# A change to a kernel

A Trainium2 kernel in raw Bass. Each change is traced through the code before it is run; then its result is given, and at the end why.

## The inputs

The reference program's inputs, by name, type and shape:

~~~text
x: float32 [6250, 256]
src: int32 [100000]
dst: int32 [100000]
edge_weight: float32 [100000]
L0_gnn_W: float32 [256, 256]
L0_gnn_b: float32 [256]
L0_mix_Wq: float32 [256, 256]
L0_mix_Wkv: float32 [512, 256]
L0_mix_Wproj: float32 [256, 256]
L0_mix_bproj: float32 [256]
L0_ffn_Wg: float32 [8, 256]
L0_ffn_bg: float32 [8]
L0_ffn_W1: float32 [8, 1024, 256]
L0_ffn_b1: float32 [8, 1024]
L0_ffn_W2: float32 [8, 256, 1024]
L0_ffn_b2: float32 [8, 256]
~~~

## The kernel

This version passes the check below. Parts that the changes do not touch are left out, as marked.

~~~python
import numpy as np
import concourse.bass as bass
from concourse import mybir
from contextlib import ExitStack
F32, F16, I32, U32, U16 = (mybir.dt.float32, mybir.dt.float16, mybir.dt.int32, mybir.dt.uint32, mybir.dt.uint16)
ALU = mybir.AluOpType
ACT = mybir.ActivationFunctionType
AX = mybir.AxisListType
P = 128
N, D = 6250, 256
NT = -(-N // P)
TAIL = N - (NT - 1) * P
NP = NT * P
E = 100000
EF = E // P
ER = E - EF * P
GT, NG = 28, 28
EC = GT * NG
RUN, SC, PC = 8, 32, 4
KG, RPT = SC // RUN, P // RUN
# ... lines 21 to 26 stand in the diff
NE, H, TOP = 8, 1024, 2
MT = (TOP * N + NE * (P - 1)) // P
HB = H // P
DH = D // P
HEAD = 32
EPS = 1e-5
DEN_MIN = 1e-6
MISC = 3888
REC = 2440
CH = DH * NE * H // 1024
ROW = 2 * D + 2 * NE
class Arena:
    def __init__(self, t, cols):
        self.t, self.at, self.cols = t, 0, cols
    def take(self, n, dt=F32):
        words = n if dt in (F32, I32, U32) else -(-n // 2)
        words += words % 2
        a = self.t[:, self.at:self.at + words]
        self.at += words
        assert self.at <= self.cols, (self.at, self.cols)
        return (a if dt == F32 else a.bitcast(dt))[:, 0:n]
class Core:
    pass
def part_of(at, n):
    return slice(at, at + n) if isinstance(at, int) else bass.ds(at, n)
def matrix(a, n, m):
    return a.rearrange("p (n m) -> p n m", n=n, m=m)
class Chain:
    def __init__(self, e, sem):
        self.e, self.sem, self.n, self.k = e, sem, 0, 0
    def enter(self, i, per):
        self.before = self.n + self.k
# ... lines 59 to 62 left out
    def add(self, ins):
        self.k += 1
        ins.then_inc(self.sem, 1)
    def sync(self):
        self.e.wait_ge(self.sem, self.n + self.k)
    def link(self, ins):
        self.add(ins)
        self.sync()
def build(nc, A, out):
    ctx = ExitStack()
    with ctx:
        c = Core()
        c.sem = nc.alloc_semaphore
# ... lines 76 to 78 left out
        c.rec = sb("rec", REC, I32)
        c.pos = sb("pos", ET, I32)
        c.misc = sb("misc", MISC)
        k = Arena(sb("consts", 656), 656)
        c.ident = k.take(P)
        c.ident16 = k.take(P, F16)
        c.before = k.take(P, F16)
        c.column = k.take(P)
        c.idx = [k.take(UG, I32) for _ in range(3)]
# ... lines 88 to 93 left out
        ps = ctx.enter_context(nc.psum_tensor("ps", [P, 8 * 512], F32))
        c.bank = [ps[:, 512 * i:512 * i + 512] for i in range(8)]
        c.wide = [ps[:, 1024 * i:1024 * i + 1024] for i in range(4)]
        wide16 = c.big[:, :].bitcast(F16)
        c.w1 = [wide16[:, part * 16384:(part + 1) * 16384] for part in range(2)]
        c.w2 = wide16[:, 32768:65536]
        c.w2_parts = c.w2.rearrange("p (n a d) -> p n a d", a=2, d=D)
        c.acc3 = matrix(c.acc[:, :], NT, D)
        dram = lambda name, shape, dt=F32: nc.dram_tensor(name, shape, dt).ap()
        c.rec_d = dram("rec_d", (ET * RPT + NG * KG * P, RUN * PC), F16)
        c.blk_d = dram("blk_d", (1, ET), I32)
        c.z_d = dram("z_d", (NP, 2 * D), F16)
        c.xT_d = dram("xT_d", (NP, D))
        c.out = out
# ... lines 108 to 113 stand in the diff
        route(nc, c, A)
        experts(nc, c, A)
class Turn:
    def __init__(self, j, u, more=True):
        self.j, self.u, self.i, self.more = j, u, j * 4 + u, more
        self.fresh = isinstance(j, int) and j == 0
    def next(self):
        return Turn(self.j + self.u // 3, (self.u + 1) % 4)
def rank(nc, c, A):
    big, misc, rec = Arena(c.big, 32768), Arena(c.misc, MISC), Arena(c.rec, REC)
    rec.t = c.rec[:, :].bitcast(F32)
    hots = big.take(NT * EC, F16)
# ... lines 126 to 133 left out
    blk_i = big.take(EC, I32)
    int1, int2, int3 = (a.bitcast(I32) for a in (mask, upto, base))
# ... lines 136 to 139 left out
    runs_i = big.take(2 * NG, I32)
    inreal, tiles_f, end = (big.take(2) for _ in range(3))
    tiles_i = big.take(2, I32)
    dd16 = matrix(big.take(2 * NG, F16), NG, 2)
    few = big.take(2, F16)
    ring = Arena(c.big, 32768)
    slot_hot = [matrix(ring.take(P * GT, F16), P, GT) for _ in range(2)]
    col_hot = [matrix(ring.take(SC * GT, F16), GT, SC) for _ in range(2)]
    prod = [ring.take(PC * SC * GT, F16).rearrange("p (n k c) -> p n k c", k=PC, c=SC) for _ in range(2)]
    pieces = ring.take(PC * EC * 2, F16).rearrange("p (k n a) -> p k n a", k=PC, a=2)
    cleared = -(-ring.at // (EC // 2))
    masks = [ring.take(SC * GT, U16) for _ in range(2)]
    assert ring.at <= NT * EC // 2 and cleared < NT
    pairs = pieces.bitcast(I32)[:, :, :, 0]
    prod32 = [p.bitcast(I32) for p in prod]
    tile_no = rec.take(ET)
    started = rec.take(ET, F16)
    blk_row = rec.take(ET, I32)
    numbers = big.at
    src, dst, wgt = (big.take(EC, I32) for _ in range(3))
    zeros = big.take(P * PC // 2)
    ones_row = big.take(P)
    most2, clamp, s_f, both = (big.take(4) for _ in range(4))
    bits = big.take(2, I32)
    nos = Arena(c.big, numbers + 3 * EC)
    nos.at = numbers
    slot_no = matrix(nos.take(P * GT, F16), P, GT)
    col_no = nos.take(SC, F16)
    kconst, shifted = misc.take(NG * KG), misc.take(NG * KG)
    slot16, col16 = (misc.take(EC, F16) for _ in range(2))
    to = misc.take(NG * KG, I32)
    what = [misc.take(SC * PC, F16) for _ in range(4)]
    st = matrix(misc.take(NT * 6), NT, 6)
    var, std = misc.take(NT), misc.take(NT)
    wz = matrix(misc.take(DH * D), DH, D)
    xn = [misc.take(D) for _ in range(2)]
    zo = [misc.take(2 * D, F16) for _ in range(2)]
    xT = [matrix(misc.take(D), DH, P) for _ in range(2)]
    counts, row = c.wide[0], c.wide[1]
    prefix = [c.wide[u] for u in (1, 2, 0)]
    firsts, begins, diffs = c.bank[4][:, 0:NG], c.bank[4][:, 64:65], c.bank[4][:, 128:128 + NG]
    sort_ps = [c.bank[u][:, 0:PC * SC] for u in range(2)]
    tr_ps = [c.bank[4 + u][:, 0:D] for u in range(2)]
    z_ps = [c.bank[6 + u][:, 0:D] for u in range(2)]
    dest_at = matrix(c.bank[6][:, 0:2 * NG * KG], NG * KG, 2)
    Z = NT // (NG // 4)
    SHARE = ((0, 1), (2, 3), (4, 5), (6,))
    def passed(e, sem, s, m):
        if not (s.fresh and m < 2):
            e.wait_ge(sem, s.j * Z + (m if m == 0 else m - 1))
# ... lines 190 to 194 left out
    S = lambda name: c.sem("rank_" + name)
    s_src, s_load, s_x, s_wz, s_blank, s_out, s_spread = map(S, ("src", "load", "x", "wz", "blank", "out", "spread"))
    s_sum = [S("sum0"), S("sum1")]
    s_pick, s_sums, s_mean, s_started = map(S, ("pick", "sums", "mean", "started"))
    s_preset, s_x0, s_zero, s_g, s_c, s_k, s_cast = map(S, ("preset", "x0", "zero", "gpsimd", "vector", "consts", "cast"))
    s_hot, s_cnt, s_runs, s_sta, s_end, s_row, s_blkrow, s_delta, s_diff, s_base = map(S, (
        "hot", "counts", "runs", "starts", "end", "row", "blkrow", "delta", "diff", "base"))
    s_pre, s_pos, s_ind, s_dest, s_to, s_int, s_piece = map(S, ("prefix", "pos", "ind", "dest", "to", "ints", "pieces"))
    s_var, s_std, s_norm, s_xn, s_tr, s_xt, s_z, s_zh, s_zo = map(S, ("var", "std", "norm", "xn", "tr", "xt", "z", "zhigh", "zo"))
    s_max, s_mt, s_mr, s_mb, s_scale, s_whi, s_wlo = map(S, ("max", "most_t", "most_r", "most_b", "scale", "whigh", "wlow"))
    s_zs, s_xs = [S("zstore0"), S("zstore1")], [S("xstore0"), S("xstore1")]
    s_col, s_mask, s_hots, s_prod, s_sorted, s_what = map(S, ("colhot", "colmask", "slothot", "prod", "sorted", "what"))
    s_sc = [S(f"scatter{u}") for u in range(4)]
    cols = [(0, 512), (512, EC)]
    inputs = ((src, A["src"]), (dst, A["dst"]), (wgt, A["edge_weight"].bitcast(I32)))
# ... lines 210 to 214 left out
    with nc.Block(no_gpsimd_drain=True) as block:
        @block.sync
        def _(e):
            for n, (t, a) in enumerate(inputs):
                sem = s_load if n else s_src
                e.dma_start(t[:, 0:EF], a[0:EF * P].rearrange("(p t) -> p t", p=P)).then_inc(sem, 16)
                if n == 0:
                    e.wait_ge(s_preset, 3)
                e.dma_start(t[0:ER, EF:EF + 1], a[EF * P:E].rearrange("(p t) -> p t", t=1)).then_inc(sem, 16)
            e.wait_ge(s_x0, 1)
            e.dma_start(c.acc3[:, 0:last, :], A["x"][0:last * P, :].rearrange("(t p) d -> p t d", p=P)).then_inc(s_x, 16)
            e.dma_start(c.acc3[0:TAIL, last, :], A["x"][last * P:N, :]).then_inc(s_x, 16)
            e.dma_start(wz, A["gnn_wT"]).then_inc(s_wz, 16)
            e.wait_ge(s_spread, 1)
            blank = zeros.bitcast(F16)
            for t in range(0, ET, P):
                k = min(P, ET - t)
                e.dma_start(c.rec_d[t * RPT:(t + k) * RPT, :].rearrange("(t s) w -> t (s w)", s=RPT),
                            blank[0:k, :]).then_inc(s_blank, 16)
            e.wait_ge(s_blkrow, 1)
            e.dma_start(c.blk_d, blk_row[0:1, :]).then_inc(s_out, 16)
            def store(s):
                for m in SHARE[s.u]:
                    e.wait_ge(s_xt, s.j * Z + m + 1)
                    e.dma_start(c.xT_d[bass.ds((s.j * Z + m) * P, P), :].rearrange("p (h n) -> p h n", h=DH),
                                xT[m % 2]).then_inc(s_xs[m % 2], 16)
                for m in SHARE[s.u]:
                    e.wait_ge(s_zo, s.j * Z + m + 1)
                    e.dma_start(c.z_d[bass.ds((s.j * Z + m) * P, P), :], zo[m % 2]).then_inc(s_zs[m % 2], 16)
            for i in range(NG):
                store(Turn(i // 4, i % 4, i < NG - 1))
            e.wait_ge(s_out, 16)
            for sems in (s_zs, s_xs):
                e.wait_ge(sems[0], 16 * (NT // Z * 4))
                e.wait_ge(sems[1], 16 * (NT // Z * 3))
        @block.gpsimd
        def _(e):
# ... lines 252 to 257 left out
            e.iota(zeros.bitcast(F16).rearrange("p (n k) -> p n k", k=PC)[:, :, 0], pattern=[[NP // 4 // P, P]], base=0,
# ... lines 259 to 263 left out
            g.add(e.memset(few, 1.0))
            g.add(e.memset(inreal, 1.0))
            g.add(e.memset(c.valid, 1.0))
            iota(dummies, [[KR, NG]], base=ET * RPT)
# ... lines 268 to 271 left out
            select(few, few, ALU.is_gt, NT - 1, [[0, 2]], -1)
# ... lines 273 to 277 left out
            iota(tile_no, [[1, ET]])
# ... lines 279 to 297 left out
            e.wait_ge(s_blank, 16 * -(-ET // P))
            e.wait_ge(s_to, 1)
            def scatter(s):
                e.wait_ge(s_what, s.i + 1)
                for n in range(KG):
                    k = s.i * KG + n
                    e.indirect_dma_start(out=c.rec_d, out_offset=bass.IndirectOffsetOnAxis(ap=to[:, k:k + 1], axis=0),
                                         in_=what[s.u][:, n * RUN * PC:(n + 1) * RUN * PC],
                                         in_offset=None).then_inc(s_sc[s.u], 16)
# ... lines 307 to 310 left out
        @block.vector
        def _(e):
# ... lines 313 to 325 left out
            v.link(e.tensor_scalar(blk_i, src, 7, None, ALU.logical_shift_right))
# ... lines 327 to 329 left out
            e.wait_ge(s_load, 64)
# ... lines 331 to 334 left out
            e.tensor_copy(c.ident16, c.ident).then_inc(s_cast, 1)
            e.tensor_copy(c.before, before_f).then_inc(s_cast, 1)
            e.wait_ge(s_mt, 1)
            v.link(e.tensor_reduce(clamp[0:2, 0:1], c.bank[7][0:2, 0:P], AX.X, ALU.max))
            v.link(e.tensor_scalar(clamp[0:2, 0:1], clamp[0:2, 0:1], 2.0 ** -60, 2.0 ** 60, ALU.max, ALU.min))
            v.link(e.tensor_scalar(bits[0:2, 0:1], clamp[0:2, 0:1].bitcast(I32), 0x7F800000, None, ALU.bitwise_and))
            v.add(e.tensor_scalar(s_f[0:2, 0:1].bitcast(I32), bits[0:2, 0:1], -1.0, (254.0 + GAIN) * 2 ** 23, ALU.mult, ALU.add))
            v.link(e.tensor_scalar(s_f[0:2, 1:2].bitcast(I32), bits[0:2, 0:1], GAIN * 2 ** 23, None, ALU.subtract))
# ... lines 343 to 345 left out
            v.add(e.tensor_copy(c.gscale, c.bank[7][:, 256:258]))
            v.link(e.tensor_copy(both, c.bank[7][:, 256:260]))
# ... lines 348 to 351 left out
            v.link(e.tensor_scalar(runs_i[:, NG:2 * NG], runs_i[:, 0:NG], 3, None, ALU.logical_shift_right))
            v.link(e.tensor_copy(fresh_runs, runs_i[:, NG:2 * NG]))
            v.link(e.tensor_tensor_scan(runs_before, ones, fresh_runs, 0.0, ALU.mult, ALU.add))
            v.link(e.tensor_scalar(tiles_i[:, 0:1], runs_before[:, NG - 1:NG], RPT - 1.0, None, ALU.add))
            v.link(e.tensor_scalar(tiles_i[:, 1:2], tiles_i[:, 0:1], 4, None, ALU.logical_shift_right))
# ... lines 357 to 364 left out
            v.link(e.tensor_scalar(end[:, 1:2], begins, float(RPT), None, ALU.mult))
# ... lines 366 to 394 left out
            def whole(n):
# ... lines 396 to 402 left out
                elif n == 2:
                    e.wait_ge(s_int, 1)
                    e.tensor_scalar(blk_i, dst, 2, None, ALU.logical_shift_right).then_inc(s_int, 1)
# ... lines 406 to 409 left out
            for b in range(NT):
                e.wait_ge(s_pre, b + 1)
                e.copy_predicated(place, onehot[:, b, :].bitcast(U16), prefix[b % 3][:, 0:EC]).then_inc(s_pos, 1)
# ... lines 413 to 419 left out
            e.tensor_tensor(to, dest_at[:, :, 1], shifted, ALU.add).then_inc(s_to, 1)
# ... lines 421 to 424 left out
            v.add(e.tensor_scalar(blk_i, int1, 10, None, ALU.logical_shift_right))
            v.add(e.tensor_scalar(int2, int1, RUN - 1, None, ALU.bitwise_and))
            v.link(e.tensor_scalar(int3, int1, 3, P - 1, ALU.logical_shift_right, ALU.bitwise_and))
            v.add(e.scalar_tensor_tensor(out=col16, in0=blk_i, scalar=float(RUN), in1=int2, op0=ALU.mult, op1=ALU.add))
            v.link(e.tensor_copy(slot16, int3))
            def column(s):
                across = lambda a: a.rearrange("p (n a) -> p n a", a=1)
                e.tensor_tensor(col_hot[s.u % 2], one(col_no).to_broadcast([P, GT, SC]),
                                across(col16[:, part_of(s.i * GT, GT)]).to_broadcast([P, GT, SC]), ALU.is_equal).then_inc(s_col, 1)
            def hot(s):
# ... lines 435 to 437 left out
                edges = part_of(s.i * GT, GT)
                e.tensor_tensor(slot_hot[u], slot_no, one(slot16[:, edges]).to_broadcast([P, P, GT]), ALU.is_equal).then_inc(s_hots, 1)
                e.wait_ge(s_mask, s.i + 1)
                e.tensor_tensor(prod32[u], masks[u].bitcast(I32).rearrange("p (n k c) -> p n k c", n=GT, k=1).to_broadcast([P, GT, PC, SC // 2]),
                                pairs[:, :, edges].rearrange("p k (n c) -> p n k c", c=1).to_broadcast([P, GT, PC, SC // 2]),
# ... lines 443 to 452 left out
        @block.scalar
        def _(e):
            e.wait_ge(s_k, 2)
            e.copy(pick1, c.ident[:, 0:NT].rearrange("p (t a) -> p t a", a=1).to_broadcast([P, NT, P])).then_inc(s_pick, 1)
            e.wait_ge(s_x, 32)
            junk = [matrix(a, 1, D) for a in xn] + [xT[0].rearrange("p h n -> p (h n)").rearrange("p (a d) -> p a d", a=1)]
            def total(sem, n):
                e.wait_ge(s_mean if n else s_x, 1 if n else 32)
                e.nop().then_inc(sem, 2)
                with e.Fori(0, NT // 7) as i:
                    for u in range(7):
                        at = bass.ds(i * 7 + u, 1)
                        to = junk[2 if u == 6 else u % 2]
                        e.wait_ge(sem, i * 7 + u + 1)
                        if n == 0:
                            l = e.activation(to, c.acc3[:, at, :], ACT.Copy, accum_out=st[:, at, 0])
                        else:
                            l = e.activation(to, c.acc3[:, at, :], ACT.Square, bias=c.mean[:, at], accum_out=st[:, at, 1])
                        l.then_inc(sem, 1)
                e.wait_ge(sem, NT + 2)
# ... lines 473 to 479 left out
            e.copy(pieces[:, 0, :, :], twice(blk_i)).then_inc(s_piece, 1)
# ... lines 481 to 483 left out
            def norm(s, m):
                passed(e, s_tr, s, m)
                at = s.j * Z + m
                e.activation(xn[m % 2], c.acc3[:, part_of(at, 1), :], ACT.Identity, bias=c.nbias[:, part_of(at, 1)],
                             scale=c.rstd[:, part_of(at, 1)]).then_inc(s_xn, 1)
            def turned(s, m):
                e.wait_ge(s_tr, s.j * Z + m + 1)
                passed(e, s_z, s, m)
                stored(e, s_xs, s, m)
                e.copy(xT[m % 2], matrix(tr_ps[m % 2], DH, P)).then_inc(s_xt, 1)
# ... lines 494 to 504 left out
            e.wait_ge(s_row, 1)
            e.activation(blk_row[0:1, :], row[0:1, 0:ET], ACT.Copy, scale=float(D)).then_inc(s_blkrow, 1)
            mask(Turn(0, 0))
            def evict(s):
# ... lines 509 to 511 left out
                e.copy(what[s.u].rearrange("p (c k) -> p c k", k=PC),
                       matrix(sort_ps[s.u % 2], PC, SC).rearrange("p k c -> p c k")).then_inc(s_what, 1)
            def sorting(s):
                for m in SHARE[s.u]:
                    turned(s, m)
# ... lines 517 to 526 left out
        @block.tensor
        def _(e):
# ... lines 529 to 541 left out
            e.transpose(c.bank[7][0:2, 0:P], most2[:, 0:2], c.ident).then_inc(s_mt, 1)
            e.wait_ge(s_mr, 1)
            e.matmul(c.bank[7][:, 256:260], ones_row[0:2, :], both[0:2, :], start=True, stop=True).then_inc(s_mb, 1)
# ... lines 545 to 585 left out
            e.matmul(row[0:1, 0:512], few[:, 0:1], started[:, 0:512], start=True, stop=True)
            e.matmul(row[0:1, 512:ET], few[:, 0:1], started[:, 512:ET], start=True, stop=True).then_inc(s_row, 1)
            e.wait_ge(s_to, 1)
            def gather(s):
# ... lines 590 to 594 left out
                for n in range(GT):
                    l = e.matmul(matrix(sort_ps[u], PC, SC), slot_hot[u][:, :, n], prod[u][:, n, :, :],
# ... lines 597 to 623 left out
            chain.enter(j - 1, 2 * per)
        for u in range(2):
            body(Step(j, u))
    if chain:
        chain.leave(steps // 2 - 1)
    body(Step(steps // 2, 0, False))
def edges(c):
    return matrix(c.rec[:, 0:2 * ET].bitcast(F16), ET, 4)
def collect(nc, c):
    misc = Arena(c.big, 32768)
    TR = -(-ET // P)
    loaded = [misc.take(P * PC, F16) for _ in range(TR)]
# ... lines 636 to 642 stand in the diff
        def _(e):
# ... lines 644 to 660 stand in the diff
            e.copy(q_i, parts[1]).then_inc(s_q, 1)
            for k in (2, 3):
                e.wait_ge(s_tr, k + 1)
                e.copy(marks[:, :, k], parts[k]).then_inc(s_w, 1)
# ... lines 665 to 670 stand in the diff
            e.wait_ge(s_tr, 2)
            v.add(e.scalar_tensor_tensor(out=marks.bitcast(U16)[:, :, 0], in0=parts[0], scalar=4.0, in1=dst_i,
                                         op0=ALU.mult, op1=ALU.add))
            v.add(e.tensor_copy(marks[:, :, 1], q_i))
            e.wait_ge(s_w, 2)
            v.sync()
def graph(nc, c, A):
# ... lines 678 to 684 stand in the diff
    marks = edges(c)
    CW, CN = 512, 32
    big = Arena(c.big, CN * CW)
    raw1 = c.big[:, CN * CW:2 * CN * CW]
    staged = [raw1[:, (CN - 4 + u) * CW:(CN - 3 + u) * CW] for u in range(4)]
    staged_last = [c.rec[:, u * CW:(u + 1) * CW].bitcast(F32) for u in (0, 1, 2, 0)]
    raw2 = [big.take(CW) for _ in range(4)]
    wq, wk, wv, wp = (matrix(big.take(DH * D), DH, D) for _ in range(4))
    xT = [matrix(big.take(D), DH, P) for _ in range(4)]
    turned = [big.take(D) for _ in range(2)]
    ex = [big.take(D) for _ in range(2)]
# ... lines 696 to 703 left out
    most2, clamp, s_f, both = (big.take(4) for _ in range(4))
    bits = big.take(2, I32)
    flat = {k: A[k].rearrange("p a b -> p (a b)") for k in ("w1T", "w2T")}
    turns, LOOPS, B0, PACE = ET // UG, ET // (2 * UG), 13, 7
    tiles_of = lambda at: min(2 * UG, ETM - at * 2 * UG)
    assert UG < tiles_of(LOOPS - 1) and ETM % 2 == 0
# ... lines 710 to 712 left out
    assert FB >= NT + 3 and SCALED + 3 <= FB + AB and split_at[1] + 2 * CN <= ETM
    def chunk_at(n):
        for layer in range(2):
            if 0 <= n - split_at[layer] < 2 * CN:
                return layer, (n - split_at[layer]) // 2, (n - split_at[layer]) % 2
        return None, 0, 0
    out_ps = [c.bank[k // 2][:, k % 2 * D:k % 2 * D + D] for k in range(BG)]
    ctx_ps, tr_ps = matrix(c.bank[3][:, 0:DH * (P + 1)], DH, P + 1), c.bank[3][:, 0:D]
    k_ps, q_ps = [c.bank[4 + u][:, 0:D] for u in range(2)], [matrix(c.bank[4 + u][:, 0:D], DH, P) for u in range(2)]
    v_ps, pj_ps = [c.bank[6 + u][:, 0:D] for u in range(2)], c.bank[7][:, 0:D]
    nd_ps = matrix(c.bank[6][:, 0:DH * (P + 4)], DH, P + 4)
# ... lines 724 to 730 stand in the diff
        "k", "k_relu", "k_exp", "kf", "vz", "vo", "vend", "ctx", "sums"))
    s_q, s_qr, s_qe, s_qf = map(S, ("q", "q_relu", "q_exp", "qf"))
    s_nd, s_den, s_inv, s_at, s_tr, s_aT, s_pj, s_mix = map(S, ("nd", "den", "inverse", "at", "tr", "aT", "pj", "mix"))
    s_raw1, s_raw2, s_red = [S(f"raw1_{k}") for k in range(4)], [S(f"raw2_{k}") for k in range(4)], S("reduced")
    s_staged, s_last = [S(f"staged{k}") for k in range(4)], [S(f"last{k}") for k in range(3)]
    s_bmax, s_mt, s_mr, s_mb, s_scale, s_hi, s_lo = map(S, ("most", "most_t", "most_r", "most_b", "scale", "hi", "lo"))
    idx = c.idx
    first = lambda q: isinstance(q, int) and q == 0
    def live(s):
        return not isinstance(s, int) or 0 <= s < NT
    def wait(e, sem, n):
        if not (isinstance(n, int) and n <= 0):
            e.wait_ge(sem, n)
    def weight(layer, n, m):
        if layer == 0:
            return c.w1[n][:, part_of(m * CW, CW)]
        return c.w2_parts[:, part_of(m * (CW // D), CW // D), n, :]
    def unsplit(layer, m):
        if layer == 0:
            return raw1[:, part_of(m * CW, CW)]
        return matrix(staged_last[m - CN + 4] if m >= CN - 4 else staged[m % 4], CW // D, D)
    with nc.Block(no_gpsimd_drain=True) as block:
        @block.sync
        def _(e):
# ... lines 755 to 758 left out
            def block_of_x(s, u):
                e.dma_start(xT[u], c.xT_d[part_of(s * P, P), :].rearrange("p (h n) -> p h n", h=DH)).then_inc(s_x[u], 16)
            def w1_chunk(m, u, free):
                if free:
                    e.wait_ge(s_red, m - 3)
                e.dma_start(raw1[:, part_of(m * CW, CW)], flat["w1T"][:, part_of(m * CW, CW)]).then_inc(s_raw1[u], 16)
            def w2_chunk(m, u):
                e.wait_ge(s_red, CN + m - 3)
                e.dma_start(raw2[u], flat["w2T"][:, part_of(m * CW, CW)]).then_inc(s_raw2[u], 16)
# ... lines 768 to 802 left out
            def stage(m, to, sem):
                e.dma_start(to, flat["w2T"][:, part_of(m * CW, CW)]).then_inc(sem, 16)
            e.wait_ge(s_lo, CN)
            for u in range(4):
                stage(u, staged[u], s_staged[u])
            with e.Fori(1, CN // 4 - 1) as j:
                for u in range(4):
                    e.wait_ge(s_lo, j * 4 + u + (CN - 3))
                    stage(j * 4 + u, staged[u], s_staged[u])
            e.wait_ge(s_near, 3 * CW // 2 // UG)
            for u in range(4):
                if u == 3:
# ... lines 815 to 823 stand in the diff
                                     in_offset=bass.IndirectOffsetOnAxis(ap=idx[u][:, k:k + 1], axis=0)).then_inc(s_row[k], 16)
        @block.gpsimd
        def _(e):
            for q in range(turns - 1):
                gather(e, q, q % 3)
            gather(e, turns - 1, (turns - 1) % 3, tiles_of(LOOPS - 1) - UG)
        @block.scalar
        def _(e):
            def fetch(q):
# ... lines 833 to 839 stand in the diff
                wait(e, s_same, n + 1)
                k, q = (t - HG) % UG, j * 2 + (t - HG) // UG
                wait(e, s_mm[k], q + 1)
                for half in range(2):
                    e.activation(hot[t % HG][:, half, :], same[t % OG], ACT.Copy,
                                 scale=near[n // UG % 3][:, t % UG, 1 + half:2 + half]).then_inc(s_hot, 1)
            def features(h, k, s):
                u = 1 - h % 2
                if k == 2 and live(s - 1):
                    e.wait_ge(s_k, s)
                    e.activation(turned[u], k_ps[u], ACT.Relu, scale=-1.0).then_inc(s_kr, 1)
                if k == 3 and live(s - 1):
                    e.wait_ge(s_kr, s)
                    wait(e, s_kf, s - 2)
                    e.activation(ex[u], turned[u], ACT.Exp, scale=-1.0).then_inc(s_ke, 1)
                if k == 4 and live(s - 1):
# ... lines 856 to 858 left out
                    if isinstance(s, int) and s == NT:
                        for m in range(DH):
                            e.copy(o[:, m, P:P + 1], c.valid).then_inc(s_vend, 1)
                        e.activation(o[:, :, 0:P], matrix(v_ps[u], DH, P), ACT.Copy, scale=c.valid).then_inc(s_vo, 1)
                    else:
                        e.copy(o[:, :, 0:P], matrix(v_ps[u], DH, P)).then_inc(s_vo, 1)
            def attention(h, k, b):
                u = 1 - h % 2
                flat_q = lambda a: a.rearrange("p a b -> p (a b)")
                if k == 2 and live(b - 1):
                    e.wait_ge(s_q, b)
                    e.activation(turned[u], flat_q(q_ps[u]), ACT.Relu, scale=-1.0).then_inc(s_qr, 1)
                if k == 3 and live(b - 1):
# ... lines 872 to 876 left out
                    e.activation(ex[u], turned[u], ACT.Exp, scale=-1.0).then_inc(s_qe, 1)
                if k == 5 and live(b - 5):
                    e.wait_ge(s_tr, b - 4)
                    wait(e, s_pj, b - 6)
                    e.copy(aT[(b - 5) % 2], matrix(tr_ps, DH, P)).then_inc(s_aT, 1)
# ... lines 882 to 893 left out
            def turn(j, at):
                for t in range(tiles_of(at)):
                    n = j * 2 * UG + t
# ... lines 897 to 904 left out
                    if t % UG == 6:
                        if j * 2 + t // UG + 2 < turns:
                            fetch(j * 2 + t // UG + 2)
# ... lines 908 to 913 left out
        def compare(e, j, t):
            wait(e, s_hot, 2 * (j * (2 * UG) + t - OG + 1))
            e.tensor_scalar(same[t % OG], c.column16, near[(j * 2 + t // UG) % 3][:, t % UG, 0:1], None, ALU.is_equal).then_inc(s_same, 1)
        @block.vector
        def _(e):
# ... lines 919 to 960 left out
            def add_bias(s):
                rows_of = c.acc3[:, part_of(s, 1), :]
# ... lines 963 to 966 left out
            def add_mix(b):
                e.wait_ge(s_pj, b + 1)
                rows_of = c.acc3[:, part_of(b, 1), :]
                e.tensor_tensor(rows_of, rows_of, pj_ps.rearrange("p (a d) -> p a d", a=1), ALU.add).then_inc(s_mix, 1)
                e.wait_ge(s_mix, b + 1)
            def most_of(m, k):
                if k == 4:
                    h = m % 4
                    if m < CN:
                        e.wait_ge(s_raw1[h], 16 * (m // 4 + 1))
                        part = raw1[:, part_of(m * CW, CW)]
# ... lines 978 to 980 left out
                    e.tensor_reduce(most[:, part_of(m, 1)], part, AX.X, ALU.max, apply_absolute_value=True).then_inc(s_red, 1)
            def scales(h, k):
# ... lines 983 to 989 left out
                if k == 5 and h == 2:
# ... lines 991 to 993 left out
                    v.link(e.tensor_scalar(bits[0:2, 0:1], clamp[0:2, 0:1].bitcast(I32), 0x7F800000, None, ALU.bitwise_and))
                    v.add(e.tensor_scalar(s_f[0:2, 0:1].bitcast(I32), bits[0:2, 0:1], -1.0, 257.0 * 2 ** 23, ALU.mult, ALU.add))
                    v.link(e.tensor_scalar(s_f[0:2, 1:2].bitcast(I32), bits[0:2, 0:1], 3.0 * 2 ** 23, None, ALU.subtract))
# ... lines 997 to 1008 left out
            def turn(j, at):
                _, starts = nc.values_load_multi_w_load_instructions(
                    c.pos[0:1, part_of(j * (2 * UG), 2 * UG)], engines=[mybir.EngineType.DVE], min_val=0, max_val=(NT - 1) * D,
                    skip_runtime_bounds_check_because="a count of at most NT - 1 ends, times D")
                for t in range(tiles_of(at)):
                    q, k, n = j * 2 + t // UG, t % UG, t + LEAD
                    s, x = divmod(j * 2 * UG + t, PACE)
                    h, b = s % 4, s - FB
                    layer, m, u = chunk_at(j * 2 * UG + t)
                    if n == UG or n == 2 * UG and at < LOOPS - 1:
                        e.wait_ge(s_near, j * 2 + n // UG + 1)
# ... lines 1020 to 1031 left out
                    rows_of = c.acc[:, bass.ds(starts[t], D)]
                    if k:
                        e.wait_ge(s_add[k - 1], q + 1)
                    elif not first(q):
                        e.wait_ge(s_add[UG - 1], q)
# ... lines 1037 to 1040 left out
                    if t % 2 == 0:
                        e.wait_ge(s_mm[k + 1], q + 1)
                    e.scalar_tensor_tensor(out=rows_of, in0=out_ps[t % BG], scalar=c.gain, in1=rows_of,
                                           op0=ALU.mult, op1=ALU.add).then_inc(s_add[k], 1)
# ... lines 1045 to 1051 left out
        @block.tensor
        def _(e):
# ... lines 1054 to 1115 left out
            def product(j, t):
                q, k = j * 2 + t // UG, t % UG
                e.wait_ge(s_hot, 2 * (j * 2 * UG + t + 1))
                e.wait_ge(s_row[k], 16 * (q + 1))
                if t % 2 == 0:
                    wait(e, s_add[(k - BG + 1) % UG], j * 2 + (t - BG + 1) // UG + 1)
                o, w = out_ps[t % BG], hot[t % HG]
                e.matmul(o, w[:, 0, :], rows[k][:, 0:D], start=True, stop=False)
                e.matmul(o, w[:, 0, :], rows[k][:, D:2 * D], start=False, stop=False)
                e.matmul(o, w[:, 1, :], rows[k][:, 0:D], start=False, stop=True).then_inc(s_mm[k], 1)
            def turn(j, at):
                for t in range(tiles_of(at)):
                    s, x = divmod(j * 2 * UG + t, PACE)
# ... lines 1129 to 1141 left out
def route(nc, c, A):
    misc, more, pos = Arena(c.misc, MISC), Arena(c.rec, REC), Arena(c.pos, ET)
# ... lines 1144 to 1146 left out
    c.slot = [pos.take(NT, I32) for _ in range(TOP)]
    c.expert = pos.take(MT, I32)
    c.token = pos.take(MT, I32)
# ... lines 1150 to 1158 left out
    xn = [misc.take(D) for _ in range(XB)]
    xT = [matrix(misc.take(2 * D, F16), 2 * DH, P) for _ in range(2)]
    tok = [misc.take(ROW, F16) for _ in range(TB)]
    misc.at = MISC - P * GB
    row_no = matrix(misc.take(P * 2 * GB, F16), P, 2 * GB)
    near_no, nowhere = pos.take(NT), pos.take(MT)
    S = lambda name: c.sem("route_" + name)
    s_no = S("numbers")
    s_blank, s_acc, s_dump = map(S, ("blank", "acc", "dump"))
    s_w, s_v, s_var, s_std, s_ones, s_xn, s_tr, s_xt, s_gate, s_hi, s_lo = map(S, (
        "weights", "vector", "var", "std", "ones", "xn", "tr", "xt", "gate", "hi", "lo"))
    s_score, s_half, s_wh, s_wl = S("score"), S("half"), S("gate_hi"), S("gate_lo")
    s_st, s_acc0 = [S(f"store{k}") for k in range(TB)], S("acc_first")
    tr_ps = [matrix(c.bank[4 + u][:, 0:D].bitcast(F16), 2 * DH, P) for u in range(2)]
    g_ps = [matrix(c.bank[u][:, 0:GB * 2 * NE], GB, 2 * NE) for u in range(2)]
    bg_ps = c.bank[2][:, 0:NE]
    with nc.Block(no_gpsimd_drain=True) as block:
        @block.sync
        def _(e):
            e.dma_start(wg, A["gate_wT"]).then_inc(s_w, 16)
            e.dma_start(bg[0:1, :], A["gate_b"]).then_inc(s_w, 16)
            e.wait_ge(s_blank, TB)
            for i in range(NT):
                e.wait_ge(s_lo, i + 1)
                e.dma_start(c.tok_d[i * P:i * P + P, :], tok[i % TB].bitcast(F32)).then_inc(s_st[i % TB], 16)
            e.dma_start(c.tok_d[NP:NP + P, :], tok[(NT - 1) % TB].bitcast(F32)).then_inc(s_dump, 16)
        @block.vector
# ... lines 1186 to 1252 left out
        @block.gpsimd
        def _(e):
            e.iota(near_no, pattern=[[0, NT // GB], [P, GB]], base=1, channel_multiplier=1,
                   allow_small_or_imprecise_dtypes=True).then_inc(s_no, 1)
            e.iota(row_no, pattern=[[1, P], [0, 2 * GB]], base=0, channel_multiplier=0,
                   allow_small_or_imprecise_dtypes=True).then_inc(s_no, 1)
            e.iota(nowhere, pattern=[[0, MT]], base=NP + 1, channel_multiplier=1,
                   allow_small_or_imprecise_dtypes=True).then_inc(s_no, 1)
            for i in range(NT):
                e.wait_ge(s_hi, i + 1)
                e.tensor_tensor(tok[i % TB][:, D:2 * D], xn[i % XB], tok[i % TB][:, 0:D], ALU.subtract).then_inc(s_lo, 1)
        @block.scalar
        def _(e):
            def deviation(g):
                e.wait_ge(s_var, g + 1)
                e.activation(std[:, g * GB:g * GB + GB], var[:, g * GB:g * GB + GB], ACT.Sqrt).then_inc(s_std, 1)
            def rows_out(g):
                full = GB if g < NT // GB - 1 else GB - 1
                e.dma_start(c.out[g * GB * P:(g * GB + full) * P, :].rearrange("(t p) d -> p t d", p=P),
                            c.acc3[:, g * GB:g * GB + full, :]).then_inc(s_acc0 if g < 3 else s_acc, 16)
            def high(i):
                e.wait_ge(s_xn, i + 1)
                if i >= TB:
                    e.wait_ge(s_st[i % TB], 16 * (i // TB))
                    e.wait_ge(s_tr, i - TB + 1)
                e.copy(tok[i % TB][:, 0:D], xn[i % XB]).then_inc(s_hi, 1)
            def turned_copy(i):
                e.wait_ge(s_tr, i + 1)
                if i >= 2:
                    e.wait_ge(s_gate, i - 1)
                e.copy(xT[i % 2], tr_ps[i % 2]).then_inc(s_xt, 1)
            EARLY = 4
            e.wait_ge(s_w, 32)
            e.copy(wg16[:, :, 0:NE], wg).then_inc(s_wh, 1)
            deviation(0)
            for i in range(NT + 2):
                if i < NT:
                    high(i)
                if i >= 2:
                    turned_copy(i - 2)
                if i % GB == (GB - 1 if i < GB else 5) and i < NT - GB:
                    deviation(i // GB + 1)
                if i % GB == 2 and i < EARLY * GB:
                    rows_out(i // GB)
            for g in range(EARLY, NT // GB):
                rows_out(g)
            e.dma_start(c.out[N - TAIL:N, :], c.acc3[0:TAIL, NT - 1, :]).then_inc(s_acc, 16)
        @block.tensor
        def _(e):
            def turn(i):
                e.wait_ge(s_lo, i + 1)
                if i >= 2:
                    e.wait_ge(s_xt, i - 1)
                for h in range(2 * DH):
                    l = e.transpose(tr_ps[i % 2][:, h, :], tok[i % TB][:, h * P:h * P + P], c.ident16)
                l.then_inc(s_tr, 1)
            def gate(i):
                g, n = i // GB, i % GB
                e.wait_ge(s_xt, i + 1)
                if n == 0 and g >= 2:
                    e.wait_ge(s_score, g - 1)
                o = g_ps[g % 2][:, n, :]
                for h in range(DH):
                    e.matmul(o, xT[i % 2][:, h, :], wg16[:, h, :], start=h == 0, stop=False)
                for h in range(DH):
                    l = e.matmul(o[:, 0:NE], xT[i % 2][:, DH + h, :], wg16[:, h, 0:NE], start=False, stop=h == DH - 1)
                l.then_inc(s_gate, 1)
            e.wait_ge(s_w, 32)
            e.wait_ge(s_ones, 1)
            e.matmul(bg_ps, ones[0:1, :], bg[0:1, :], start=True, stop=True)
            e.wait_ge(s_wl, 1)
            for i in range(NT + 1):
                if i < NT:
                    turn(i)
                if i >= 1:
                    gate(i - 1)
    more.at = shared
    share = c.share
    dead = Arena(c.acc, 3 * GB * D)
# ... lines 1332 to 1334 left out
    slots, after = matrix(dead.take(NE * NT), NE, NT), matrix(dead.take(NE * NT), NE, NT)
# ... lines 1336 to 1338 left out
    last_e, past, tiles, ends, shift = (dead.take(NE) for _ in range(5))
# ... lines 1340 to 1348 left out
    turned = lambda a: a.rearrange("p a b -> p b a")
# ... lines 1350 to 1352 left out
    with nc.Block(no_gpsimd_drain=True) as block:
        @block.sync
        def _(e):
            e.wait_ge(s_share, 1)
            e.wait_ge(s_dump, 16)
            for k in range(TB):
                e.wait_ge(s_st[k], 16 * len(range(k, NT, TB)))
            e.dma_start(c.tok_d[0:NP, D:ROW // 2].rearrange("(t p) w -> p t w", p=P),
                        share).then_inc(s_stored, 16)
        @block.vector
        def _(e):
# ... lines 1364 to 1383 left out
            e.tensor_tensor(turned(mask16), hot[0], hot[1], ALU.add).then_inc(s_mask, 1)
# ... lines 1385 to 1415 left out
        def _(e):
            e.wait_ge(s_gap, 1)
            e.activation(ex, gap, ACT.Exp).then_inc(s_ex, 1)
        @block.tensor
        def _(e):
            e.wait_ge(s_mask, 1)
            e.wait_ge(s_c, 1)
            e.matmul(flat(above), c.before, flat(mask16), start=True, stop=True)
            e.matmul(flat(sums), ones16, flat(mask16), start=True, stop=True).then_inc(s_cnt, 1)
    GR = NT // GB
    misc.at, more.at = 0, shared
# ... lines 1427 to 1436 left out
    s_rows, s_tiles, s_near, s_group, s_used = map(S, ("rows", "tiles", "near", "group", "used"))
    with nc.Block(no_gpsimd_drain=True) as block:
        @block.sync
        def _(e):
            e.wait_ge(s_acc, 16 * (NT // GB - 2))
            e.wait_ge(s_stored, 16)
# ... lines 1443 to 1479 left out
        def _(e):
            e.wait_ge(s_no, 4)
            def near(g):
                e.wait_ge(s_tiles, g + 1)
                if g >= 2:
                    e.wait_ge(s_used, g - 1)
                halves = lambda a, n: a.rearrange("p (k n) m -> p k n m", k=TOP)[:, :, n, :]
                for n in range(GB):
                    l = e.activation(halves(pieces[g % 2][:, :, 0, :], n),
                                     halves(hot_tile[g % 2].rearrange("p m c -> p c m"), n), ACT.Copy,
                                     scale=near_no[:, g * GB + n:g * GB + n + 1])
                l.then_inc(s_near, 1)
            for g in range(GR):
                near(g)
        @block.tensor
        def _(e):
            def sums(g):
                e.wait_ge(s_rows, g + 1)
                e.wait_ge(s_group, g + 1)
                for n in range(2 * GB):
                    l = e.matmul(who, hot_row[g % 2][:, :, n], pieces[g % 2][:, n, :, :], start=g == n == 0,
                                 stop=g == GR - 1 and n == 2 * GB - 1)
                l.then_inc(s_used, 1)
            for g in range(GR):
                sums(g)
def experts(nc, c, A):
    misc, more = Arena(c.misc, MISC), Arena(c.rec, REC)
# ... lines 1507 to 1515 left out
    more.at = NT * NE
    high, low = ([matrix(more.take(H, F16), HB, P) for _ in range(2)] for _ in range(2))
    S = lambda name: c.sem("experts_" + name)
# ... lines 1519 to 1529 left out
        _, x = nc.values_load_multi_w_load_instructions(
            c.expert[0:1, i:min(i + KNOWN, MT)], engines=[kind], min_val=0, max_val=NE - 1,
            skip_runtime_bounds_check_because="a count of at most NE - 1 ends")
# ... lines 1533 to 1561 left out
        at = x * (2 * D) + m * NE * 2 * D
# ... lines 1563 to 1569 left out
    def relu(e, i, x):
# ... lines 1571 to 1574 left out
        e.copy(weight[i % 4], shares[u][:, bass.ds(x, 1)]).then_inc(s_wt, 1)
        e.copy(b1x[u], b1[:, bass.ds(x * HB, HB)]).then_inc(s_bx, 1)
# ... lines 1577 to 1600 left out
    with nc.Block(no_gpsimd_drain=True) as block:
        @block.sync
        def _(e):
            e.dma_start(b1, A["b1T"]).then_inc(s_b, 16)
            e.dma_start(b2, A["b2"].rearrange("(a e) d -> a (e d)", a=1).to_broadcast([P, NE * D])).then_inc(s_b2, 16)
            e.wait_ge(s_b2, 16)
        @block.gpsimd
        def _(e):
            def gather(s):
                if not s.fresh:
                    e.wait_ge(s_tr, s.i - 1)
                    e.wait_ge(s_p, s.i - 1)
                e.indirect_dma_start(out=xs[s.u].bitcast(F32), out_offset=None, in_=c.tok_d,
                                     in_offset=bass.IndirectOffsetOnAxis(ap=c.token[:, s.i:s.i + 1], axis=0)).then_inc(s_xs[s.u], 16)
            def scatter(s):
                e.wait_ge(s_y, s.i + 1)
                if not s.zero:
                    e.wait_ge(s_ys[1 - s.u], 16 * (s.j + s.u))
                e.indirect_dma_start(out=c.out, out_offset=bass.IndirectOffsetOnAxis(ap=c.token[:, s.i:s.i + 1], axis=0),
                                     in_=y[s.u], in_offset=None, compute_op=ALU.add,
                                     bounds_check=N - 1, oob_is_err=False).then_inc(s_ys[s.u], 16)
            for i in range(AHEAD):
                gather(Step(i // 2, i % 2))
            for i in range(MT):
                scatter(Step(i // 2, i % 2))
                if i + AHEAD < MT:
                    gather(Step((i + AHEAD) // 2, i % 2))
            e.wait_ge(s_ys[0], 16 * (MT // 2 + 1))
            e.wait_ge(s_ys[1], 16 * (MT // 2))
        @block.scalar
        def _(e):
            e.wait_ge(s_b, 16)
            e.activation(b1, b1, ACT.Copy, scale=c.scale[:, 0:1]).then_inc(s_bias, 1)
            e.wait_ge(s_bias, 1)
            def step(i):
                u = i % 2
                e.wait_ge(s_tr, i + 1)
                if i >= 2:
                    e.wait_ge(s_h, 2 * i - 2)
                e.copy(xT[u], tr_ps[u]).then_inc(s_xt, 1)
                e.copy(shares[u], xs[u][:, 2 * D:ROW].bitcast(F32)).then_inc(s_p, 1)
            for i in range(MT + 1):
                if i < MT:
                    step(i)
                if i >= 1:
                    if (i - 1) % KNOWN == 0:
                        x = known(e, mybir.EngineType.Activation, i - 1)
                    relu(e, i - 1, x[(i - 1) % KNOWN])
                if i >= 3:
                    result(e, i - 3)
            result(e, MT - 2)
            result(e, MT - 1)
        @block.vector
        def _(e):
            def split(i, n):
                u = i % 2
                e.wait_ge(s_relu, 2 * i + 1 + n)
                if i >= 2 and n == 0:
                    e.wait_ge(s_out, i - 1)
                part = slice(n * half, (n + 1) * half)
                e.tensor_copy(high[u][:, part, :], hidden[:, part, :]).then_inc(s_high, 1)
                e.wait_ge(s_high, 2 * i + 1 + n)
                e.tensor_tensor(low[u][:, part, :], hidden[:, part, :], high[u][:, part, :], ALU.subtract).then_inc(s_low, 1)
            e.wait_ge(s_b2, 16)
            for i in range(MT + 2):
                if i < MT:
                    split(i, 0)
                if i >= 2:
                    if (i - 2) % KNOWN == 0:
                        x = known(e, mybir.EngineType.DVE, i - 2)
                    total(e, i - 2, x[(i - 2) % KNOWN])
                if i < MT:
                    split(i, 1)
        @block.tensor
        def _(e):
            x = {}
            turn(e, 0)
            for n in range(MT * HB + LAG):
                i, m = n // HB, n % HB
                if i < MT:
                    if m == 0:
                        if i % KNOWN == 0:
                            x.update(enumerate(known(e, mybir.EngineType.PE, i), i))
                        if i < MT - 1:
                            turn(e, i + 1)
                    first(e, i, x[i], m)
                if n >= LAG:
                    k = (n - LAG) // HB
                    second(e, k, x[k], (n - LAG) % HB)
_INS = ["x", "src", "dst", "edge_weight", "gnn_wT", "gnn_b", "q_wT", "kv_wT", "proj_wT", "proj_b",
        "gate_wT", "gate_b", "w1T", "b1T", "w2T", "b2"]
def kernel(**inputs):
# ... lines 1693 to 1697 left out
    rows = lambda w: w.reshape(DH, P, -1).transpose(1, 0, 2)
# ... lines 1699 to 1716 left out
~~~

## The check

Each version is built for the chip and then run in the instruction-level simulator with its race detector on. The run must end, and the outputs must be finite and agree with the reference within bounds. A version can fail by a data race, a semaphore race, a deadlock, NaN or inf, wrong values, a read of memory that it has not written, or a refusal by the build. The simulator fills memory that was never written with NaN and refuses most reads of bytes that still belong to an earlier tile.

## Change 1, to the kernel above

~~~diff
--- before.py
+++ after.py
@@ -21,6 +21,7 @@
 RUNS = (E + NG * NT * (RUN - 1)) // RUN
 ETM = (RUNS + NT * (RPT - 1)) // RPT
 UG, HG, OG, BG, LEAD = 12, 8, 4, 6, 6
+SOON = 7
 GAIN = 6
 ET = -(-ETM // (2 * UG)) * 2 * UG
 assert EC > EF and GT * P + NT * (RUN - 1) <= SC * P
@@ -108,6 +109,9 @@
         c.tok_d = dram("tok_d", (NP + P, ROW // 2))
         with nc.cleanup_on_exit():
             rank(nc, c, A)
+        arena = Arena(c.misc, MISC)
+        c.rows = [arena.take(2 * D, F16) for _ in range(UG)]
+        c.s_row = [c.sem(f"graph_row{k}") for k in range(UG)]
         with nc.cleanup_on_exit():
             collect(nc, c)
         graph(nc, c, A)
@@ -636,7 +640,9 @@
     q_i, dst_i = (misc.take(ET, I32) for _ in range(2))
     parts = [c.bank[k][:, :].bitcast(F16)[:, 0:ET] for k in range(PC)]
     S = lambda name: c.sem("collect_" + name)
+    few = misc.take(UG, I32)
     s_load, s_blk, s_tr, s_v, s_q, s_w = map(S, ("load", "blk", "tr", "vector", "q", "w"))
+    s_load0, s_few, s_soon = map(S, ("load0", "few", "soon"))
     marks = edges(c)
     with nc.Block(no_gpsimd_drain=True) as block:
         @block.sync
@@ -644,17 +650,28 @@
             for r in range(TR):
                 k = min(P, ET - r * P)
                 e.dma_start(loaded[r][0:k, :], c.rec_d[r * P * RPT:(r * P + k) * RPT, :].rearrange(
-                    "(t s) w -> t (s w)", s=RPT)).then_inc(s_load, 16)
+                    "(t s) w -> t (s w)", s=RPT)).then_inc(s_load if r else s_load0, 16)
             e.dma_start(c.pos[0:1, :], c.blk_d).then_inc(s_blk, 16)
             e.wait_ge(s_blk, 16)
         @block.tensor
         def _(e):
-            e.wait_ge(s_load, 16 * TR)
+            def turned(k, r):
+                n = min(P, ET - r * P)
+                return e.transpose(parts[k][:, r * P:r * P + n], matrix(loaded[r], P, PC)[0:n, :, k], c.ident16[0:n, 0:n])
+            e.wait_ge(s_load0, 16)
+            turned(1, 0)
+            turned(0, 0).then_inc(s_few, 1)
+            e.wait_ge(s_load, 16 * (TR - 1))
             for k in (1, 0, 2, 3):
-                for r in range(TR):
-                    n = min(P, ET - r * P)
-                    l = e.transpose(parts[k][:, r * P:r * P + n], matrix(loaded[r], P, PC)[0:n, :, k], c.ident16[0:n, 0:n])
+                for r in range(1 if k < 2 else 0, TR):
+                    l = turned(k, r)
                 l.then_inc(s_tr, 1)
+        @block.gpsimd
+        def _(e):
+            e.wait_ge(s_soon, 1)
+            for k in range(SOON):
+                e.indirect_dma_start(out=c.rows[k], out_offset=None, in_=c.z_d,
+                                     in_offset=bass.IndirectOffsetOnAxis(ap=c.idx[0][:, k:k + 1], axis=0)).then_inc(c.s_row[k], 16)
         @block.scalar
         def _(e):
             e.wait_ge(s_tr, 1)
@@ -665,6 +682,11 @@
         @block.vector
         def _(e):
             v = Chain(e, s_v)
+            e.wait_ge(s_few, 1)
+            v.link(e.tensor_copy(few, parts[1][:, 0:UG]))
+            v.link(e.tensor_scalar(few, few, 7, None, ALU.logical_shift_right))
+            e.scalar_tensor_tensor(out=c.idx[0], in0=parts[0][:, 0:UG], scalar=4.0, in1=few,
+                                   op0=ALU.mult, op1=ALU.add).then_inc(s_soon, 1)
             e.wait_ge(s_q, 1)
             v.add(e.tensor_scalar(dst_i, q_i, 7, None, ALU.logical_shift_right))
             v.link(e.tensor_scalar(q_i, q_i, P - 1, None, ALU.bitwise_and))
@@ -678,7 +700,8 @@
     misc, more = Arena(c.misc, MISC), Arena(c.rec, REC)
     more.t = c.rec[:, :].bitcast(F32)
     more.at = 2 * ET
-    rows = [misc.take(2 * D, F16) for _ in range(UG)]
+    rows, s_row = c.rows, c.s_row
+    misc.at = UG * D
     near = [matrix(misc.take(UG * 3), UG, 3) for _ in range(3)]
     hot = [matrix((misc if k < 5 else more).take(2 * P, F16), 2, P) for k in range(HG)]
     same = [(more if k else misc).take(P, F16) for k in range(OG)]
@@ -724,7 +747,7 @@
     most_ps, bias_ps = c.bank[5], c.bank[7][:, 0:D]
     S = lambda name: c.sem("graph_" + name)
     s_near, s_idx, s_g, s_same, s_hot = map(S, ("near", "idx", "gpsimd", "same", "hot"))
-    s_row, s_mm, s_add = ([S(f"{name}{k}") for k in range(UG)] for name in ("row", "mm", "add"))
+    s_mm, s_add = ([S(f"{name}{k}") for k in range(UG)] for name in ("mm", "add"))
     s_w, s_w2, s_ones, s_v, s_b1, s_bias, s_added = map(S, ("weights", "weights2", "ones", "vector", "b1", "bias", "added"))
     s_x = [S(f"x{k}") for k in range(4)]
     s_k, s_kr, s_ke, s_kf, s_vz, s_vo, s_vend, s_ctx, s_bd = map(S, (
@@ -815,9 +838,9 @@
                     e.wait_ge(s_lo, 2 * CN - 3)
                 stage(CN - 4 + u, staged_last[u], s_last[u % 3])
         def gather(e, q, u, tiles=UG):
-            for k in range(tiles):
-                if k == 0:
-                    e.wait_ge(s_idx, q + 1)
+            for k in range(SOON if q == 0 else 0, tiles):
+                if q and k == 0:
+                    e.wait_ge(s_idx, q)
                 if not first(q):
                     e.wait_ge(s_mm[k], q)
                 e.indirect_dma_start(out=rows[k], out_offset=None, in_=c.z_d,
@@ -833,7 +856,8 @@
                 u = q % 3
                 if q >= 3:
                     e.wait_ge(s_mm[UG - 1], q - 2)
-                e.copy(idx[u], marks.bitcast(U16)[:, part_of(q * UG, UG), 0]).then_inc(s_idx, 1)
+                if q:
+                    e.copy(idx[u], marks.bitcast(U16)[:, part_of(q * UG, UG), 0]).then_inc(s_idx, 1)
                 e.copy(near[u], marks[:, part_of(q * UG, UG), 1:4]).then_inc(s_near, 1)
             def weigh(j, t):
                 n = j * (2 * UG) + t
~~~

### Trace

1. The diff, hunk by hunk.
 - `SOON = 7`.
 - After `rank`: `c.rows` (12 tiles of 512 fp16) from `c.misc`, and `c.s_row` (12 semaphores).
 - `collect` takes `few` (12 int32) from `c.big`, and `s_load0, s_few, s_soon`.
 - Sync: the load r = 0 counts on `s_load0`, the rest on `s_load`.
 - PE: `turned(1, 0)` and `turned(0, 0)` run early into banks 1 and 0, the latter incrementing `s_few`; the remaining transposes follow a wait on `s_load`.
 - GpSimd: seven gathers from `c.z_d` into `c.rows[0..6]` after `s_soon`.
 - DVE: three new instructions on banks 1 and 0, `few` and `c.idx[0]`.
 - `graph`: reuses `c.rows` and `c.s_row`, sets `misc.at = UG * D`, starts gather q = 0 at k = 7, shifts the `s_idx` counts by one, and skips the `idx` copy for q = 0.

2. Sizes. NT = 49. RUNS = (100000 + 28·49·7)//8 = 13700. ETM = (13700 + 735)//16 = 902. ET = 38·24 = 912. TR = 8, and the last r has 912 − 896 = 16 rows. Each `parts[k]` is 912 fp16 = 1824 bytes, inside bank k of 2048 bytes. The early transposes fill columns 0 to 127, which cover the 12 columns used.

3. Rows memory. 12 tiles of 512 fp16 take 12·256 = 3072 words, and `misc.at = UG * D` = 3072, so graph's later tiles stay where they were. Does anything in `collect` use `c.misc`? Its arena is `Arena(c.big, 32768)`, so the printed lines do not. The earlier users `zo` and `xT` are released by rank's sync, which waits for 16·28 and 16·21 on `s_zs` and `s_xs`. Those waits also show `z_d` written before the gathers. Closed.

4. Index values. The old path: `q_i` is parts[1], `dst_i` is `q_i` shifted right by 7, and the index is 4·parts[0] + `dst_i`. The new path copies parts[1][:, 0:12] to `few`, shifts it by 7, and forms 4·parts[0] + `few` into `c.idx[0]`. The formula is the same, with the output int32 rather than U16. `v.link` waits after each of the first two instructions, so `few` is complete before its next reader. The stt has one PSUM input and one SBUF input, which is within the one-PSUM-input limit. Closed.

5. Counts in `graph`. Fetch(0) no longer increments `s_idx`; fetch(1) makes it 1, and gather q = 1 waits `s_idx` ≥ 1. q = 2 waits for 2, and the last, q = turns − 1 = 75, waits for 75. Gather q = 0 runs k = 7..11 on `s_row[7..11]`, while `s_row[0..6]` get their 16 in `collect`. The product at q = 0 waits 16 on each, so every one has exactly one DMA. `idx[0]` is rewritten at q = 3 after `s_mm[11]` ≥ 1, which follows all twelve first gathers since the products run in order and each waits its `s_row[k]`. Closed; fetch's printed guard is unchanged.

6. Load semaphores. `s_load0` has one DMA and a wait for 16; `s_load` has seven and a wait for 112, the full sum. No partial count is waited on. `s_few` rides on `turned(0, 0)`; PE matmuls complete in program order by the Trainium skill's TensorE page, so `turned(1, 0)` is complete too. Closed.

7. PSUM access around the early read. PE order is: wait `s_load0`; write bank 1 columns 0–127; write bank 0 columns 0–127 with `s_few`; wait `s_load` ≥ 112; then for k = 1 write bank 1 columns 128–911, and for k = 0 write bank 0 columns 128–911. DVE order is: wait `s_few` ≥ 1; `tensor_copy(few, parts[1][:, 0:UG])` reads bank 1; shift in SBUF; stt reads `parts[0][:, 0:UG]` in bank 0, then `s_soon`.
 Does anything hold `turned(1, 1)` until DVE has read bank 1? PE's only wait between them is `s_load`, which the sync DMAs raise without regard to DVE. `s_v` and `s_soon` are never waited on by PE. So DVE's read of bank 1 and PE's transposes r = 1..7 into bank 1 are unordered, all 128 partitions on both sides. The stt and `turned(0, 1..7)` are equally unordered in bank 0.

8. Do disjoint columns excuse it? The Trainium skill's PSUM page says a TensorE write with a VectorE read on one bank and quadrant at once is a collision even at disjoint columns, with wrong data for the reader, and asks that guards go by bank, not address. The surrounding kernel guards this way: `if t % 2 == 0: e.wait_ge(s_mm[k + 1], q + 1)` makes DVE wait until both halves of a bank are written before it reads either. The old `collect` read bank 1 only after `s_tr` ≥ 1, with all its transposes complete. The new read drops that.

9. Could timing separate them? The seven remaining loads are queued directly behind the first, with nothing tying them to DVE; a delay in DVE or an early arrival lets them overlap. On a typical schedule the short DVE instructions may finish first, but no semaphore says so, and a race detector looks at ordering.

10. The ACT copy `q_i` of bank 1 follows `s_tr` ≥ 1, likewise with no edge from DVE's first `tensor_copy` of bank 1. That is a second unordered pair in the same bank, of two engines reading. The GpSimd gathers read `c.idx[0]` after `s_soon`, which is ordered.

11. Weighing. Indices, counts, row memory and the index handover close. The early DVE reads of banks 1 and 0 against PE's continuing writes to those banks have no ordering on any path; this fault, like step 10's second pair in bank 1, is met in `collect`, before any output. It should be reported as a PSUM bank conflict. The remaining doubt is whether the detector judges by ordering or by actual overlap in time. The forecast is a data race.

Verdict before the run: it fails with a data race (chance of passing: 17 in 100).

### Result

The version failed with a data race.

~~~text
PsumBankConflict: PSUM bank conflict (core 0): PE WRITE(ps) and the earlier DVE READ(ps) both use PSUM bank 1, partitions 0-31, and nothing orders them: the earlier instruction is DVE instruction #295 and engine PE is only synchronized with DVE instructions through #294.
Prior Instruction I-4240 : DVE TensorCopy wait:S[collect_few]>=1 out=[dt.int32@big_set+3872:[[32768, 128], [1, 12]]] in=[dt.float16@ps_set+1024:[[8192, 128], [1, 12]]]  update:S[collect_vector]++1
Current Instruction I-4175 :  PE Matmult wait:S[collect_load]>=112 out=[dt.float16@ps_set+1152:[[8192, 128], [1, 128]]] in=[dt.float16@consts_set+256:[[1312, 128], [1, 128]], dt.float16@big_set+513:[[65536, 128], [4, 128]]] start_tensor_calc=True stop_tensor_calc=True is_transpose=True tile_size=(128, 128) tile_position=(0, 0) 
~~~

## Trying a fix

Step 7 found this: DVE #295 is the `tensor_copy` of `few`, and I-4175 is `turned(1, 1)`, with only `collect_load` >= 112 before it. PE must wait for `s_soon`, whose `scalar_tensor_tensor` follows that copy; the one wait also guards bank 0 and the ACT read.

~~~diff
--- before.py
+++ after.py
@@ -663,4 +663,5 @@
             turned(0, 0).then_inc(s_few, 1)
             e.wait_ge(s_load, 16 * (TR - 1))
+            e.wait_ge(s_soon, 1)
             for k in (1, 0, 2, 3):
                 for r in range(1 if k < 2 else 0, TR):
~~~

`s_soon` rises once the last early DVE reader has finished, and `v.link` orders the bank 1 copy before it. PE then writes both banks afterwards, and ACT's copy follows through `s_tr`. No cycle arises: DVE needs only `s_few`, which PE raises earlier. The count stays 1, shared by two waiters that consume nothing, and no space is added. What remains is a hidden fault in gathers that stay in flight past `collect`; their semaphores and rows are allocated outside it, so a pass is likely. Chance of passing: 90 in 100.

The patched version passed the check.

The pass confirms that `e.wait_ge(s_soon, 1)` on PE cures the fault in the simulator; the patched version was not run on a chip. It gives up the overlap of the three early DVE instructions with PE's remaining transposes, those for k = 2 and 3 included, whose banks no early read touches. The seven early gathers stay. No run tested the bank 0 pair alone, and no other printed place needs the same mend.

## Why change 1 failed

The deciding rule is a PSUM conflict per bank and partition group, whatever the columns; the check applies it, and the Trainium skill's PSUM page states it. Before the change, `collect` read bank 1 only after `s_tr` ≥ 1 and bank 0 only after `s_tr` ≥ 2, each when all transposes into that bank were complete.

A chip could be harmed: that page says overlapping accesses raise an error and give the reader wrong data. Whether they overlap depends on timing (not run).

The trace in hindsight. Steps 7 and 8 decided it: no wait holds PE back, and disjoint columns do not excuse the bank. The result settles step 11's doubt: the message complains that nothing orders the pair.

Step 3 is false in "The earlier users `zo` and `xT`". By the printed `take` calls `xT` starts at word 3306, past the 3072 words of `c.rows`, and `zo` at 2794, under only the last two rows, which `collect` does not gather. The seven early gathers fill words 0 to 1791, formerly `kconst` through `std` and the start of `wz`, `to` and `what` included. The scatters' final waits are not in the printed lines, so that closing was partly unsupported; the patched version keeps these gathers and the check reports nothing.

Step 10's second pair, ACT and DVE reading bank 1, is ordered in the patched version: PE raises `s_tr` only after its wait on `s_soon`, which follows DVE's read.

To carry over. When part of a PSUM bank is read early on another engine, check that every other engine's access to that bank in the same group of 32 partitions, at whatever columns, is ordered before or after that read. Where it is not, add the wait, or place the data read early in another bank or another group of 32 partitions.
